# A change to a kernel

A Trainium2 kernel in raw Bass. Each change is traced through the code before it is run; then its result is given, and at the end why.

## The inputs

From the reference program:

~~~python
kernel_name = 'mk_gnn_resnorm_d4_gnn_r32_5fd1a9'
~~~

The reference program's inputs, by name, type and shape:

~~~text
x: float32 [3125, 64]
src: int32 [53125]
dst: int32 [53125]
edge_attr_8: float32 [53125, 8]
edge_type_16: int32 [53125]
edge_type_9: int32 [53125]
L0_gnn_W1: float32 [136, 64]
L0_gnn_b1: float32 [64]
L0_gnn_W2: float32 [64, 64]
L0_gnn_b2: float32 [64]
L1_gnn_weights: float32 [3, 18, 64, 64]
L1_gnn_biases: float32 [3, 18, 64]
L2_gnn_weight: float32 [16, 64, 64]
L3_gnn_W1: float32 [64, 64]
L3_gnn_a1s: float32 [64]
L3_gnn_a1d: float32 [64]
L3_gnn_b1: float32 [64]
L3_gnn_W2: float32 [64, 64]
L3_gnn_a2s: float32 [64]
L3_gnn_a2d: float32 [64]
L3_gnn_b2: float32 [64]
L3_gnn_W3: float32 [64, 64]
L3_gnn_a3s: float32 [64]
L3_gnn_a3d: float32 [64]
L3_gnn_b3: float32 [64]
~~~

## The kernel

This version passes the check below. Parts that the changes do not touch are left out, as marked.

~~~python
import concourse.bass as bass
from concourse import mybir
from contextlib import ExitStack
N, F, E, NREL, NTYPE = 3125, 64, 53125, 9, 16
P = 128
BLOCKS = -(-N // P)
NP_ = BLOCKS * P
TILES = -(-E // P)
EP = TILES * P
STEPS = TILES + BLOCKS - 1
TROW = TILES // 4
SROW = STEPS // 4
GS = 4
GROUPS = STEPS // GS
# ... lines 15 to 21 stand in the diff
EPS = 1e-5
def gnn_kernel(nc, x, ints, attr_t, w0_pq, w0_attr, w0_out, w1, w2, w3, w3_t, a3, b3, out):
    fp32, bf16, i32 = mybir.dt.float32, mybir.dt.bfloat16, mybir.dt.int32
    ALU, ACT, AX = mybir.AluOpType, mybir.ActivationFunctionType, mybir.AxisListType
    ds = bass.ds
    src_rows = nc.dram_tensor("src_rows", [NP_, F], fp32).ap()
# ... lines 28 to 33 stand in the diff
        def sb(name, shape, dt=fp32):
            return ctx.enter_context(nc.sbuf_tensor(name, shape, dt))
        sems = {}
        def S(name):
            if name not in sems:
                sems[name] = ctx.enter_context(nc.semaphore(name))
            return sems[name]
# ... lines 41 to 43 left out
        def carve(cols):
            a = arena[:, at[0]:at[0] + cols]
            at[0] += cols
            assert at[0] <= STEPS * P // 2
            return a
        ints_sb = carve(4 * 512).bitcast(i32)
        edge_f = carve(4 * 512)
# ... lines 51 to 76 stand in the diff
        ones = sb("ones", [P, P])
        tile_no = sb("tile_no", [TROW, 4])
        node_base = sb("node_base", [P, BLOCKS])
        small = sb("small", [P, 64])
        node_loc = sb("node_loc", [P, STEPS])
        src_lo = sb("src_lo", [P, STEPS], bf16)
# ... lines 83 to 104 stand in the diff
        scan = sb("scan", [SROW, 512])
# ... lines 106 to 111 left out
        w3_sb = sb("w3_sb", [F, F + 2])
# ... lines 113 to 121 stand in the diff
            return c25[:, n * BLOCKS:(n + k) * BLOCKS]
        LAYERS = ["l0", "l2", "g0", "g1", "g2"]
        XG = [min(4, BLOCKS - 4 * q) for q in range(-(-BLOCKS // 4))]
        def pipeline(eng, iteration, lag):
            for k in range(RING):
                iteration(0, k)
            with eng.Fori(1, OUTER) as o:
                for k in range(RING):
                    iteration(o, k)
            for k in range(lag):
# ... lines 132 to 146 stand in the diff
                eng.wait_ge(sem, value)
        block = ctx.enter_context(nc.Block())
        @block.sync
# ... lines 150 to 157 stand in the diff
            sp.wait_ge(S("p_staged"), len(XG))
            sp.dma_start(src_rows.rearrange("(b p) f -> p b f", p=P),
                         xv(node_h[:, 0:BLOCKS * F])).then_inc(S("l0_table"), 16)
            sp.wait_ge(S("keys_staged"), 1)
            sp.dma_start(keys[0:1, :], small[0:1, 0:1]).then_inc(S("keys_out"), 16)
            sp.dma_start(keys[1:STEPS * P + 1, :].rearrange("(q f) o -> q (f o)", q=SROW),
                         scan[:, :]).then_inc(S("keys_out"), 16)
            sp.dma_start(seg_max[STEPS * P:STEPS * P + 1, :], small[0:1, 1:2]).then_inc(S("keys_out"), 16)
# ... lines 166 to 178 stand in the diff
                sp.wait_ge(S("rel_staged_v"), b + 1)
                sp.wait_ge(S("rel_staged_a"), b + 1)
# ... lines 181 to 183 left out
            for n in range(3):
                if n:
                    sp.wait_ge(S("weights_free"), n)
                sp.dma_start(w3_sb[:, 0:F], w3[n]).then_inc(S("w3_in"), 16)
                sp.dma_start(w3T_sb[:, :], w3_t[n]).then_inc(S("w3_in"), 16)
                sp.dma_start(a3_sb[:, :], a3[n]).then_inc(S("w3_in"), 16)
                if n:
                    sp.wait_ge(S("gat_done"), n)
                sp.dma_start(b3_sb[:, :], b3[n].to_broadcast([P, F]))\
                  .then_inc(S("b3_in"), 16)
                sp.wait_ge(S("gat_h"), (n + 1) * len(XG))
                sp.dma_start(gat_rows[n].rearrange("(b p) f -> p b f", p=P),
                             xv(node_h[:, :], F + 2)[:, :, 0:F]).then_inc(S("gat_table"), 16)
                sp.wait_ge(S("gat_scanned"), n + 1)
                sp.dma_start(seg_max[0:STEPS * P, :].rearrange("(q f) o -> q (f o)", q=SROW),
                             scan[:, :]).then_inc(S("seg_max_out"), 16)
            sp.wait_ge(S("ln_done"), 4)
            full = N // P
            sp.dma_start(out[0:full * P, :].rearrange("(b p) f -> p b f", p=P),
                         xv(X[:, 0:full * F])).then_inc(S("out_done"), 16)
            sp.dma_start(out[full * P:N, :], X[0:N - full * P, full * F:BLOCKS * F]).then_inc(S("out_done"), 16)
# ... lines 205 to 211 stand in the diff
            pool.iota(tile_no[:, :], [[1, 4]], base=0, channel_multiplier=4,
                      allow_small_or_imprecise_dtypes=True)
            pool.iota(node_base[:, :], [[P, BLOCKS]], base=-1, channel_multiplier=0,
                      allow_small_or_imprecise_dtypes=True)
# ... lines 216 to 221 left out
            for m in (ident, ident_bf):
                pool.affine_select(out=m[:, :], in_=m[:, :], compare_op=ALU.not_equal, fill=1.0,
                                   base=0, pattern=[[-1, P]], channel_multiplier=1)
            pool.affine_select(out=next_row, in_=next_row, compare_op=ALU.not_equal,
                               fill=1.0, base=1, pattern=[[-1, TROW]], channel_multiplier=1)
# ... lines 227 to 242 stand in the diff
            pool.memset(carry[:, :], -BIG).then_inc(S("presets"), 1)
            def gathers(li, table, freed, before=0):
                def group(o, k):
                    reached(pool, S(freed), before + (o - 1) * RING + k + 1)
                    if not isinstance(o, int):
                        pool.sem_inc(S("slot_free"), 1)
                        pool.wait_ge(S("idx_staged"), li * (GROUPS + 1) + 2 + (o - 1) * RING + k)
                        pool.sem_inc(S("slot_free"), 1)
                    for s in range(GS):
                        c = k * GS + s
                        pool.indirect_dma_start(
                            rows_ring[:, c * GW:c * GW + F], None, table,
                            bass.IndirectOffsetOnAxis(ap=idx_ring[:, c:c + 1], axis=0))\
                            .then_inc(S(f"rows_in{k}"), 16)
                pool.wait_ge(S("idx_staged"), li * (GROUPS + 1) + 1)
                for k in range(RING):
                    group(0, k)
                return group
            def rest(group):
                with pool.Fori(1, OUTER) as o:
                    for k in range(RING):
                        group(o, k)
# ... lines 265 to 276 stand in the diff
                pool.wait_ge(S("seg_max_out"), 16 * (n + 1))
# ... lines 278 to 284 left out
        def _(act):
            A = nc.scalar
# ... lines 287 to 295 left out
            def first_indices(idx):
                A.activation(idx_ring[:, :], idx[:, 0:RING * GS], ACT.Copy).then_inc(S("idx_staged"), 1)
            def next_indices(idx, o, k, lag, li):
                g, kk = o * RING + k - lag, (k - lag) % RING
                act.wait_ge(S(f"rows_in{kk}"), 64 * (li * OUTER + o + (k - lag) // RING + 1))
                A.activation(idx_ring[:, kk * GS:(kk + 1) * GS], idx[:, ds((g + RING) * GS, GS)], ACT.Copy)\
                    .then_inc(S("idx_staged"), 1)
            act.wait_ge(S("presets"), 1)
            copy_XT(0)
            for q, nb in enumerate(XG):
                act.wait_ge(S("q_read"), q + 1)
# ... lines 307 to 312 stand in the diff
                if live(o, k, 0):
# ... lines 314 to 330 stand in the diff
                    .then_inc(S("sum_T"), 1)
# ... lines 332 to 335 left out
            for b in range(BLOCKS):
# ... lines 337 to 339 left out
                A.activation(rel_stage[:, (b % 2) * 1024 + 512:(b % 2 + 1) * 1024],
                             bank(2 + (b % 2) * 2 + 1), ACT.Copy).then_inc(S("rel_staged_a"), 1)
            first_indices(rel_idx)
            def l2(o, k):
                if live(o, k, 0):
# ... lines 345 to 349 left out
                    act.wait_ge(S("l2_srcT_psum"), g + 1)
# ... lines 351 to 359 stand in the diff
                act.wait_ge(S("gat_wa_psum"), n + 1)
                A.activation(w3_sb[:, F:F + 2], bank(7, 0, 2, F), ACT.Copy).then_inc(S("gat_wa"), 1)
                for q, nb in enumerate(XG):
                    act.wait_ge(S("gat_h_psum"), n * len(XG) + q + 1)
# ... lines 364 to 368 left out
                A.activation(col(8), col(7), ACT.Exp).then_inc(S("gat_self_w"), 1)
                def gat(o, k, n=n, before=n * GROUPS):
                    if live(o, k, 0):
# ... lines 372 to 379 stand in the diff
                        w = wtmp[:, 24 + kk % 2 * GS:24 + kk % 2 * GS + GS]
                        reached(act, S("gat_scaled"), before + g - 1)
                        A.activation(w, wtmp[:, 16 + kk % 2 * GS:16 + kk % 2 * GS + GS], ACT.Exp)\
# ... lines 383 to 397 stand in the diff
            V = nc.vector
            n_linked = [0]
            def link(ins):
                n_linked[0] += 1
                ins.then_inc(S("dve_chain"), 1)
                dve.wait_ge(S("dve_chain"), n_linked[0])
# ... lines 404 to 431 left out
            blk, tmp, vld = sf[:, 0:STEPS], sf[:, STEPS:2 * STEPS], sf[:, 2 * STEPS:3 * STEPS]
            V.tensor_copy(tile_row[:, FRONT:FRONT + STEPS], bank(2, 0, STEPS, 1))
            V.tensor_copy(src_idx[:, 0:STEPS], bank(4, 0, STEPS))
# ... lines 435 to 443 stand in the diff
            link(V.tensor_scalar(tmp, node_loc[:, :], 0.0, None, ALU.is_ge))
            link(V.scalar_tensor_tensor(out=vld, in0=node_loc[:, :], scalar=float(P), in1=tmp,
# ... lines 446 to 453 left out
            for q, nb in enumerate(XG):
                dve.wait_ge(S("pq_psum"), q + 1)
                V.tensor_copy(xv(nA[:, q * 4 * F:(q * 4 + nb) * F]),
                              xv(bank(2 + q % 2, 0, nb * P), P)[:, :, F:2 * F]).then_inc(S("q_read"), 1)
            dve.wait_ge(S("q_read"), len(XG))
            qv = q_parts.rearrange("p (b a f) -> p b a f", a=3, f=F)
            link(V.tensor_copy(qv[:, :, 0, :], xv(nA[:, :])))
            link(V.tensor_tensor(xv(nB[:, :]), xv(nA[:, :]), qv[:, :, 0, :], ALU.subtract))
# ... lines 462 to 496 stand in the diff
                        iota_bf[:, 0:P].unsqueeze(1).to_broadcast([P, GS, P]),
                        src_lo[:, ds(g * GS, GS)].unsqueeze(2).to_broadcast([P, GS, P]), ALU.is_equal)
                    V.tensor_tensor(
                        bucket_hot[:, k % 2 * GS * 226:(k % 2 + 1) * GS * 226].rearrange("p (s c) -> p s c", s=GS),
# ... lines 501 to 521 stand in the diff
            link(V.tensor_scalar(col(10), col(10), 1.0, None, ALU.max))
# ... lines 523 to 585 left out
            V.memset(acc[:, :], 0.0).then_inc(S("arena_free"), 1)
            dve.wait_ge(S("arena_free"), 1)
            def l2(o, k):
                if live(o, k, 0):
# ... lines 590 to 592 left out
                    V.tensor_tensor(
                        hot_T[:, k % 2 * 512:k % 2 * 512 + 512].rearrange("p (s c) -> p s c", s=GS),
# ... lines 595 to 603 stand in the diff
                link(V.tensor_copy(dst(0), value))
                link(V.tensor_tensor(rest, value, dst(0), ALU.subtract))
# ... lines 606 to 608 left out
            for n in range(3):
                dve.wait_ge(S("gat_h"), (n + 1) * len(XG))
# ... lines 611 to 616 left out
                def pick(o, k, before=n * GROUPS):
                    if live(o, k, 0):
                        g = o * RING + k
# ... lines 620 to 626 stand in the diff
                        V.tensor_tensor(pv, pv, bank(4 + k % 2, 0, 100).rearrange("p (s c) -> p s c", s=GS),
                                        ALU.mult).then_inc(S("gat_p1"), 1)
                        dve.wait_ge(S("gat_p1"), 2 * (before + g) + 2)
# ... lines 630 to 633 left out
                V.tensor_tensor_scan(scan[:, :], seg_start[:, :], bank(6, 0, 512, SROW), -BIG,
                                     ALU.add, ALU.max).then_inc(S("gat_scan1"), 1)
                dve.wait_ge(S("gat_tail_psum"), n + 1)
                V.tensor_tensor_scan(carry[:, 1:SROW + 1], row_start[:, :], bank(7, 0, SROW, 1), -BIG,
                                     ALU.add, ALU.max).then_inc(S("gat_carry"), 1)
# ... lines 639 to 654 left out
                def gat(o, k, before=n * GROUPS):
                    if live(o, k, 0):
                        g = o * RING + k
                        hots(g, k, "gat_summed", before).then_inc(S("gat_hots"), 1)
                    if live(o, k, 2):
                        g, kk = o * RING + k - 2, k - 2
                        dve.wait_ge(S("gat_expanded"), before + g + 1)
# ... lines 662 to 666 left out
                        dve.wait_ge(S("gat_z"), 2 * (before + g) + 1)
                        V.scalar_tensor_tensor(out=z, in0=z, scalar=0.2, in1=z, op0=ALU.mult, op1=ALU.max)\
                            .then_inc(S("gat_z"), 1)
# ... lines 670 to 678 stand in the diff
                link(V.tensor_tensor(xv(nB[:, :]), hv[:, :, 0:F], wide(8), ALU.mult))
# ... lines 680 to 688 left out
                if n < 2:
                    V.tensor_scalar(nA[:, :], nB[:, :], 0.0, None, ALU.max).then_inc(S("gat_done"), 1)
# ... lines 691 to 694 left out
        def _(pe):
            T = nc.tensor
# ... lines 697 to 716 left out
            for a in range(4):
                for j in range(4):
# ... lines 719 to 725 stand in the diff
                                sf[:, 3 * STEPS:4 * STEPS].rearrange("p (q j) -> p j q", j=4)[:, j, :],
                                ident[:, :])
            i.then_inc(S("keys_psum"), 1)
            for q, nb in enumerate(XG):
# ... lines 730 to 733 left out
                for s in range(nb):
                    b = 4 * q + s
# ... lines 736 to 766 stand in the diff
                    reached(pe, S("l0_pre"), g - 1)
                    pe.wait_ge(S(f"attr_in{kk % 5}"), 64 * (2 * o + kk // 5 + 1))
# ... lines 769 to 775 stand in the diff
                    i.then_inc(S("l0_expanded"), 1)
                if live(o, k, 0):
# ... lines 778 to 780 left out
                    for s in range(GS):
                        i = T.matmul(bank(6, 0, 226), src_hot[:, (k % 2 * GS + s) * P:(k % 2 * GS + s + 1) * P],
# ... lines 783 to 790 stand in the diff
            T.matmul(bank(7, 32, 32 + BLOCKS), ones[:, :], col(12), start=True, stop=True)\
# ... lines 792 to 828 left out
            pe.wait_ge(S("xT"), 3 * len(XG))
            for b in range(BLOCKS):
# ... lines 831 to 836 left out
# ... lines 837 to 846 stand in the diff
                    reached(pe, S("l2_srcT"), g - 1)
                    for s in range(GS):
# ... lines 849 to 855 stand in the diff
# ... lines 856 to 860 left out
                for q, nb in enumerate(XG):
                    pe.wait_ge(S("xT"), (3 + n) * len(XG) + q + 1)
                    if q >= 2:
                        pe.wait_ge(S("gat_h"), n * len(XG) + q - 1)
# ... lines 865 to 883 left out
                pe.wait_ge(S("gat_picked"), (n + 1) * GROUPS)
# ... lines 885 to 894 left out
# ... lines 895 to 903 stand in the diff
                        reached(pe, S("gat_logit"), before + g - 1)
# ... lines 905 to 910 left out
                    if live(o, k, 0):
# ... lines 912 to 918 stand in the diff
    f = lambda n: np.asarray(inputs[n])
    f32, i32 = np.float32, np.int32
# ... lines 921 to 951 left out
~~~

## The check

Each version is built for the chip and then run in the instruction-level simulator with its race detector on. The run must end, and the outputs must be finite and agree with the reference within bounds. A version can fail by a data race, a semaphore race, a deadlock, NaN or inf, wrong values, a read of memory that it has not written, or a refusal by the build. The simulator fills memory that was never written with NaN and refuses most reads of bytes that still belong to an earlier tile. The race detector takes semaphore waits and drains, with what follows from them, as order. Queue order serves between TensorE's matmuls and transposes, except in the row-tile case below; on another engine it does not order a compute instruction's write after an earlier compute instruction's read, whatever the distance. It also counts as data races, when nothing orders them, two engines on one PSUM bank and 32-partition quadrant, reads included; two matmuls from different row tiles of one tiling mode into one bank and quadrant; and two Pool instructions in which different Q7 cores both read or both write the same 16 partitions, the cores being counted from each operand's start partition. A wait on an engine's compute instruction covers its earlier compute instructions. Most reads of SBUF or PSUM bytes last written under another tensor's name are refused, padding included.

## Change 1, to the kernel above

~~~diff
--- before.py
+++ after.py
@@ -15,7 +15,7 @@
 RING = 10
 OUTER = GROUPS // RING
 SPAN = 5 * GS
-FRONT = 4 * GS
+FRONT = 8 * GS
 ACC0 = F + 1 + NREL
 GW = F + 1
 BIG = 1e30
@@ -28,6 +28,7 @@
     rel_rows = nc.dram_tensor("rel_rows", [NP_ * NTYPE, F], fp32).ap()
     gat_rows = [nc.dram_tensor(f"gat_rows{n}", [NP_, F], fp32).ap() for n in range(3)]
     keys = nc.dram_tensor("keys", [STEPS * P + 1, 1], fp32).ap()
+    attr_parts = nc.dram_tensor("attr_parts", [3 * 8, EP], bf16).ap()
     seg_max = nc.dram_tensor("seg_max", [STEPS * P + 1, 1], fp32).ap()
     ctx = ExitStack()
     with ctx:
@@ -51,26 +52,30 @@
         step_of_tile = carve(4 * STEPS)
         itmp = carve(4 * 512).bitcast(i32)
         q_parts = carve(BLOCKS * 3 * F // 2).bitcast(bf16)
-        attr_ring = carve(5 * GS * P)
+        attr_ring = carve(5 * GS * P // 2).bitcast(bf16)
         w1_sb = carve(2 * NREL * F)
         w2_sb = carve(NTYPE * F)
-        relprod = carve(2 * 2 * NREL * F)
-        rel_stage = carve(2 * NTYPE * F)
+        work = carve(2 * 2 * NREL * F + 2 * NTYPE * F)
+        relprod = work[:, 0:4 * NREL * F]
+        rel_stage = work[:, 4 * NREL * F:]
+        attr_half = work[:, 0:EP // 32]
+        attr_split = work[:, EP // 32:EP // 32 * 5 // 2].bitcast(bf16)
         src_hot = carve(2 * GS * P // 2).bitcast(bf16)
         bucket_hot = carve(2 * GS * 226 // 2).bitcast(bf16)
         w0_pq_sb = carve(2 * F)
         w0_attr_sb = carve(F)
+        w0_attr_parts = carve(3 * F // 2).bitcast(bf16)
         w0_out_sb = carve(F)
         sf = carve(4 * STEPS)
         type9 = carve(STEPS)
         bucket = carve(STEPS // 2).bitcast(bf16)
         tile_row = carve(FRONT + STEPS + SPAN)[0:1, :].bitcast(i32)
         counts = carve(BLOCKS * 2 * NREL)
-        pre = carve(2 * GS * F)
         upper = carve(P)
         next_row = carve(TROW)[0:TROW, :]
-        zero_bf = carve(113).bitcast(bf16)
-        iota = sb("iota", [P, STEPS])
+        iota = carve(STEPS)
+        lane = sb("lane", [P, P])
+        zero_bf = sb("zero_bf", [P, GS * ACC0], bf16)
         iota_bf = sb("iota_bf", [P, 226], bf16)
         ident = sb("ident", [P, P])
         ident_bf = sb("ident_bf", [P, P], bf16)
@@ -83,22 +88,25 @@
         src_hi = sb("src_hi", [P, STEPS])
         src_idx = sb("src_idx", [P, STEPS + RING * GS], i32)
         rel_idx = sb("rel_idx", [P, STEPS + RING * GS], i32)
+        slot_row = sb("slot_row", [1, FRONT + STEPS + SPAN], i32)
+        first_row = sb("first_row", [1, 8 + GROUPS + 8], i32)
         block_row = sb("block_row", [1, FRONT + STEPS + SPAN], i32)
         seg_start = sb("seg_start", [SROW, 512])
         row_start = sb("row_start", [1, SROW])
         end_idx = sb("end_idx", [P, BLOCKS], i32)
         X = sb("X", [P, BLOCKS * F])
-        XT = sb("XT", [F + 1, NP_])
-        acc = sb("acc", [P, BLOCKS * ACC0])
+        xt_area = sb("xt_area", [P, NP_])
+        XT = xt_area[0:F + 1, :]
+        parts = xt_area[:, :].bitcast(bf16)
+        acc = sb("acc", [P, (BLOCKS + GS - 1) * ACC0])
         node_h = sb("node_h", [P, BLOCKS * (F + 2)])
         nA = sb("nA", [P, BLOCKS * F])
         nB = sb("nB", [P, BLOCKS * F])
         c25 = sb("c25", [P, 16 * BLOCKS])
         idx_ring = sb("idx_ring", [P, RING * GS], i32)
         rows_ring = sb("rows_ring", [P, RING * GS * GW])
-        hot_ring = sb("hot_ring", [P, 5 * GS * P])
+        hot_ring = sb("hot_ring", [P, RING * GS * P], bf16)
         hot_T = sb("hot_T", [P, 2 * GS * P], bf16)
-        msg_ring = sb("msg_ring", [P, 5 * GS * ACC0])
         as_edge = sb("as_edge", [P, STEPS])
         picked = sb("picked", [P, 2 * GS * BLOCKS])
         wtmp = sb("wtmp", [P, 4 * 2 * GS])
@@ -113,9 +121,19 @@
         w3T_sb = sb("w3T_sb", [F, F])
         a3_sb = sb("a3_sb", [F, 2])
         b3_sb = sb("b3_sb", [P, F])
+        node_loc_bf = sb("node_loc_bf", [P, STEPS], bf16)
         PS = ctx.enter_context(nc.psum_tensor("PS", [P, 8 * 512], fp32))
         def bank(n, a=0, b=512, p=P):
             return PS[0:p, n * 512 + a:n * 512 + b]
+        def part(k, a, w=ACC0):
+            v = parts[:, k % 5 * GS * 3 * ACC0:(k % 5 + 1) * GS * 3 * ACC0]
+            return v.rearrange("p (s a f) -> p s a f", s=GS, a=3)[:, :, a, 0:w]
+        def rows_in_slot(k, w=F):
+            v = rows_ring[:, k % RING * GS * GW:(k % RING + 1) * GS * GW]
+            return v.rearrange("p (s f) -> p s f", f=GW)[:, :, 0:w]
+        def scaled_rows(k):
+            v = nB[:, k % 5 * GS * GW:(k % 5 + 1) * GS * GW]
+            return v.rearrange("p (s f) -> p s f", f=GW)
         def xv(t, w=F):
             return t.rearrange("p (b f) -> p b f", f=w)
         def col(n, k=1):
@@ -132,15 +150,15 @@
                 iteration(OUTER, k)
         def live(o, k, lag):
             return not isinstance(o, int) or 0 <= o * RING + k - lag < GROUPS
-        def row_values(row, engine, most):
+        def row_values(row, engine, most, per=GS, front=FRONT):
             held = {}
             def values(o, k, lag):
                 if k % 5 == 0:
                     held["now"] = nc.values_load_multi_w_load_instructions(
-                        row[0:1, ds((o * RING + k - lag) * GS + FRONT, SPAN)], engines=[engine],
+                        row[0:1, ds((o * RING + k - lag) * per + front, 5 * per)], engines=[engine],
                         min_val=0, max_val=most,
                         skip_runtime_bounds_check_because="tile and block numbers by construction")[1]
-                return held["now"][k % 5 * GS:k % 5 * GS + GS]
+                return held["now"][k % 5 * per:(k % 5 + 1) * per]
             return values
         def reached(eng, sem, value):
             if not isinstance(value, int) or value > 0:
@@ -150,8 +168,12 @@
         def _(sp):
             sp.dma_start(ints_sb[0:TROW, :].rearrange("q (a f) -> q a f", a=4),
                          ints.rearrange("a (q f) -> q a f", q=TROW)).then_inc(S("ints_in"), 16)
+            halves = attr_t.rearrange("a (q f) -> (a q) f", q=16).rearrange("p (h f) -> p h f", h=2)
+            scratch = attr_parts.rearrange("(a r) (q f) -> (r q) a f", a=3, q=16)
+            sp.dma_start(attr_half, halves[:, 0, :]).then_inc(S("attr_half_in"), 16)
             sp.dma_start(xv(X[:, :]), x.rearrange("(b p) f -> p b f", p=P)).then_inc(S("x_in"), 16)
             for dst, s in ((w0_pq_sb[0:F + 1, :], w0_pq), (w0_attr_sb[0:8, :], w0_attr),
+                           (w0_attr_sb[8:16, :], w0_attr), (w0_attr_sb[16:24, :], w0_attr),
                            (w0_out_sb[0:F + 1, :], w0_out), (w1_sb[0:F + 1, :], w1[2]),
                            (w2_sb[0:F, :], w2)):
                 sp.dma_start(dst, s).then_inc(S("w_in"), 16)
@@ -166,13 +188,22 @@
             sp.wait_ge(S("keys_out"), 48)
             sp.dma_start(seg_start[:, :], keys[0:STEPS * P, :].rearrange("(q f) o -> q (f o)", q=SROW))\
               .then_inc(S("prev_key"), 16)
+            for h in range(2):
+                sp.wait_ge(S("attr_split"), h + 1)
+                w = EP // 32
+                sp.dma_start(scratch[:, :, h * w:(h + 1) * w],
+                             attr_split.rearrange("p (a f) -> p a f", a=3)).then_inc(S("attr_out"), 16)
+                if h == 0:
+                    sp.wait_ge(S("attr_out"), 16)
+                    sp.dma_start(attr_half, halves[:, 1, :]).then_inc(S("attr_half_in"), 16)
+            sp.wait_ge(S("attr_out"), 32)
             tile_of = row_values(tile_row, mybir.EngineType.SP, TILES - 1)
             def attrs(o, k):
                 tiles = tile_of(o, k, 0)
                 reached(sp, S("l0_expanded"), o * RING + k - 4)
                 for s in range(GS):
-                    sp.dma_start(attr_ring[0:8, (k % 5 * GS + s) * P:(k % 5 * GS + s + 1) * P],
-                                 attr_t[:, ds(tiles[s] * P, P)]).then_inc(S(f"attr_in{k % 5}"), 16)
+                    sp.dma_start(attr_ring[0:24, (k % 5 * GS + s) * P:(k % 5 * GS + s + 1) * P],
+                                 attr_parts[:, ds(tiles[s] * P, P)]).then_inc(S(f"attr_in{k % 5}"), 16)
             sp.wait_ge(S("steps_ready"), 1)
             pipeline(sp, attrs, 0)
             for b in range(BLOCKS):
@@ -205,7 +236,9 @@
             sp.wait_ge(S("out_done"), 32)
         @block.gpsimd
         def _(pool):
-            pool.iota(iota[:, :], [[1, STEPS]], base=0, channel_multiplier=0,
+            pool.iota(iota, [[1, STEPS]], base=0, channel_multiplier=0,
+                      allow_small_or_imprecise_dtypes=True)
+            pool.iota(lane[:, :], [[1, P]], base=0, channel_multiplier=0,
                       allow_small_or_imprecise_dtypes=True)
             pool.iota(iota_bf[:, :], [[1, 226]], base=0, channel_multiplier=0,
                       allow_small_or_imprecise_dtypes=True)
@@ -227,16 +260,17 @@
             pool.affine_select(out=upper[:, :], in_=upper[:, :], compare_op=ALU.is_ge, fill=0.0,
                                base=0, pattern=[[1, P]], channel_multiplier=-1).then_inc(S("consts"), 1)
             pool.wait_ge(S("consts"), 1)
-            pool.memset(XT[F:F + 1, :], 1.0).then_inc(S("row_of_ones"), 1)
+            pool.memset(xt_area[F:F + 1, :], 1.0).then_inc(S("row_of_ones"), 1)
             pool.wait_ge(S("row_of_ones"), 1)
-            pool.memset(msg_ring[:, :], 1.0)
             pool.memset(rows_ring[:, :], 1.0)
             pool.memset(zero_bf[:, :], 0.0)
             pool.memset(src_idx[:, STEPS:], 0)
             pool.memset(rel_idx[:, STEPS:], 0)
-            for row in (block_row, tile_row):
+            for row in (block_row, tile_row, slot_row):
                 pool.memset(row[:, 0:FRONT], 0)
                 pool.memset(row[:, FRONT + STEPS:], 0)
+            pool.memset(first_row[:, 0:8], 0)
+            pool.memset(first_row[:, 8 + GROUPS:], 0)
             pool.memset(small[:, 0:1], -1.0)
             pool.memset(small[:, 1:2], -BIG)
             pool.memset(small[:, 2:3], EPS)
@@ -265,12 +299,16 @@
             pool.wait_ge(S("presets"), 1)
             pool.wait_ge(S("steps_ready"), 1)
             pool.wait_ge(S("l0_table"), 16)
+            pool.wait_ge(S("pq_psum"), len(XG))
+            for k in range(5):
+                pool.memset(part(k, 0)[:, :, F:F + 1], 1.0)
+            pool.memset(small[:, 3:4], 0.0).then_inc(S("count_column"), 1)
             rest(gathers(0, src_rows, "l0_pre"))
             pool.wait_ge(S("out0_psum"), 4)
-            pool.memset(XT[F:F + 1, :], 1.0).then_inc(S("row_of_ones"), 1)
+            pool.memset(xt_area[F:F + 1, :], 1.0).then_inc(S("row_of_ones"), 1)
             pool.wait_ge(S("l2_table0"), 16 * (BLOCKS - BLOCKS // 2))
             pool.wait_ge(S("l2_table1"), 16 * (BLOCKS // 2))
-            rest(gathers(1, rel_rows, "l2_summed"))
+            rest(gathers(1, rel_rows, "l2_parts"))
             for n in range(3):
                 pool.wait_ge(S("gat_table"), 16 * (n + 1))
                 parts = gathers(2 + n, gat_rows[n], "gat_scaled", n * GROUPS)
@@ -307,6 +345,18 @@
                 A.activation(xv(node_h[:, q * 4 * F:(q * 4 + nb) * F]),
                              xv(bank(2 + q % 2, 0, nb * P), P)[:, :, 0:F], ACT.Copy)\
                     .then_inc(S("p_staged"), 1)
+            def first_part(layer, k, lag, value, before, g, func=ACT.Copy, w=F):
+                reached(act, S(f"{layer}_summed"), before + g - 4)
+                A.activation(part(k - lag, 0, w), value, func).then_inc(S(f"{layer}_part0"), 1)
+            def second_part(layer, k, lag, rest, before, g, w=F):
+                act.wait_ge(S(f"{layer}_rest"), before + g + 1)
+                A.activation(part(k - lag, 1, w), rest, ACT.Copy).then_inc(S(f"{layer}_part1"), 1)
+            w = EP // 32
+            for h in range(2):
+                act.wait_ge(S("attr_half_in"), 16 * (h + 1))
+                A.activation(attr_split[:, 0:w], attr_half, ACT.Copy).then_inc(S("attr_part0"), 1)
+                act.wait_ge(S("attr_rest"), h + 1)
+                A.activation(attr_split[:, w:2 * w], attr_half, ACT.Copy).then_inc(S("attr_part1"), 1)
             act.wait_ge(S("steps_ready"), 1)
             first_indices(src_idx)
             def l0(o, k):
@@ -314,17 +364,16 @@
                     g = o * RING + k
                     act.wait_ge(S("l0_hotT_psum"), g + 1)
                     reached(act, S("l0_expanded"), g - 1)
-                    A.activation(hot_T[:, k % 2 * 512:k % 2 * 512 + 512], bank(k % 2), ACT.Copy)\
-                        .then_inc(S("l0_hotT"), 1)
+                    A.activation(hot_T[:, k % 2 * 512:k % 2 * 512 + 512],
+                                 bank(k % 2).bitcast(bf16)[:, 0:512], ACT.Copy).then_inc(S("l0_hotT"), 1)
                 if live(o, k, 2):
-                    g, kk = o * RING + k - 2, k - 2
+                    g = o * RING + k - 2
                     act.wait_ge(S("l0_pre"), g + 1)
-                    reached(act, S("l0_summed"), g - 4)
-                    A.activation(xv(msg_ring[:, kk % 5 * GS * ACC0:(kk % 5 + 1) * GS * ACC0], ACC0)[:, :, 0:F],
-                                 xv(pre[:, kk % 2 * 256:kk % 2 * 256 + 256]), ACT.Relu)\
-                        .then_inc(S("l0_msg"), 1)
+                    first_part("l0", k, 2, xv(nB[:, (k - 2) % 5 * 256:(k - 2) % 5 * 256 + 256]), 0, g, ACT.Relu)
                     next_indices(src_idx, o, k, 2, 0)
-            pipeline(act, l0, 2)
+                if live(o, k, 3):
+                    second_part("l0", k, 3, xv(nB[:, (k - 3) % 5 * 256:(k - 3) % 5 * 256 + 256]), 0, o * RING + k - 3)
+            pipeline(act, l0, 3)
             for q, nb in enumerate(XG):
                 act.wait_ge(S("sum_T_psum"), q + 1)
                 A.activation(XT[0:F + 1, q * 512:q * 512 + nb * P], bank(q % 2, 0, nb * P, F + 1), ACT.Copy)\
@@ -351,9 +400,12 @@
                     A.activation(src_hot_T[:, ds(g * GS * P, GS * P)],
                                  bank(k % 2).bitcast(bf16)[:, 0:GS * P], ACT.Copy)\
                         .then_inc(S("l2_srcT"), 1)
-                if live(o, k, 1):
-                    next_indices(rel_idx, o, k, 1, 1)
-            pipeline(act, l2, 1)
+                if live(o, k, 2):
+                    next_indices(rel_idx, o, k, 2, 1)
+                    first_part("l2", k, 2, rows_in_slot(k - 2), 0, o * RING + k - 2)
+                if live(o, k, 3):
+                    second_part("l2", k, 3, rows_in_slot(k - 3), 0, o * RING + k - 3)
+            pipeline(act, l2, 3)
             ln_sqrt(2)
             for n in range(3):
                 copy_XT(3 + n)
@@ -372,8 +424,8 @@
                         g = o * RING + k
                         act.wait_ge(S("gat_hotT_psum"), before + g + 1)
                         reached(act, S("gat_expanded"), before + g - 1)
-                        A.activation(hot_T[:, k % 2 * 512:k % 2 * 512 + 512], bank(k % 2), ACT.Copy)\
-                            .then_inc(S("gat_hotT"), 1)
+                        A.activation(hot_T[:, k % 2 * 512:k % 2 * 512 + 512],
+                                     bank(k % 2).bitcast(bf16)[:, 0:512], ACT.Copy).then_inc(S("gat_hotT"), 1)
                     if live(o, k, 2):
                         g, kk = o * RING + k - 2, k - 2
                         act.wait_ge(S("gat_logit"), before + g + 1)
@@ -383,15 +435,17 @@
                             .then_inc(S("gat_weight"), 1)
                         act.wait_ge(S("gat_weight"), before + g + 1)
                         act.wait_ge(S(f"rows_in{kk % RING}"), 64 * ((2 + n) * OUTER + o + kk // RING + 1))
-                        reached(act, S("gat_summed"), before + g - 4)
+                        reached(act, S("gat_parts"), before + g - 4)
                         for s in range(GS):
-                            c, m = kk % RING * GS + s, kk % 5 * GS + s
-                            i = A.activation(msg_ring[:, m * ACC0:m * ACC0 + GW],
-                                             rows_ring[:, c * GW:(c + 1) * GW], ACT.Copy,
-                                             scale=w[:, s:s + 1])
+                            i = A.activation(scaled_rows(kk)[:, s, :], rows_in_slot(kk, GW)[:, s, :],
+                                             ACT.Copy, scale=w[:, s:s + 1])
                         i.then_inc(S("gat_scaled"), 1)
                         next_indices(src_idx, o, k, 2, 2 + n)
-                pipeline(act, gat, 2)
+                        act.wait_ge(S("gat_scaled"), before + g + 1)
+                        first_part("gat", k, 2, scaled_rows(kk), before, g, w=GW)
+                    if live(o, k, 3):
+                        second_part("gat", k, 3, scaled_rows(k - 3), before, o * RING + k - 3, w=GW)
+                pipeline(act, gat, 3)
             ln_sqrt(3)
         @block.vector
         def _(dve):
@@ -435,9 +489,16 @@
             V.tensor_copy(rel_idx[:, 0:STEPS], bank(5, 0, STEPS))
             V.tensor_copy(type9[:, :], bank(6, 0, STEPS))
             link(V.tensor_tensor(blk, iota[:, :], bank(2, 0, STEPS), ALU.subtract))
-            V.tensor_copy(block_row[:, FRONT:FRONT + STEPS], blk[0:1, :]).then_inc(S("steps_ready"), 1)
+            V.tensor_copy(block_row[:, FRONT:FRONT + STEPS], blk[0:1, :])
+            first_of = blk[0:1, :].rearrange("p (g s) -> p g s", s=GS)[:, :, 0]
+            V.tensor_copy(first_row[:, 8:8 + GROUPS], first_of)
+            V.tensor_tensor(slot_row[:, FRONT:FRONT + STEPS].rearrange("p (g s) -> p g s", s=GS),
+                            blk[0:1, :].rearrange("p (g s) -> p g s", s=GS),
+                            first_of.unsqueeze(2).to_broadcast([1, GROUPS, GS]), ALU.subtract)\
+                .then_inc(S("steps_ready"), 1)
             link(V.scalar_tensor_tensor(out=node_loc[:, :], in0=blk, scalar=-float(P),
                                         in1=bank(3, 0, STEPS), op0=ALU.mult, op1=ALU.add))
+            V.tensor_scalar(node_loc_bf[:, :], node_loc[:, :], -1.0, float(P), ALU.max, ALU.min)
             hi_i, lo_i = itmp[:, 0:STEPS], itmp[:, STEPS:2 * STEPS]
             V.tensor_scalar(hi_i, src_idx[:, 0:STEPS], 7, None, ALU.arith_shift_right)
             V.tensor_scalar(lo_i, src_idx[:, 0:STEPS], P - 1, None, ALU.bitwise_and)
@@ -462,35 +523,55 @@
             link(V.tensor_copy(qv[:, :, 1, :], xv(nB[:, :])))
             link(V.tensor_tensor(xv(nA[:, :]), xv(nB[:, :]), qv[:, :, 1, :], ALU.subtract))
             V.tensor_copy(qv[:, :, 2, :], xv(nA[:, :])).then_inc(S("q_parts"), 1)
+            w = EP // 32
+            for h in range(2):
+                dve.wait_ge(S("attr_part0"), h + 1)
+                V.tensor_tensor(attr_half, attr_half, attr_split[:, 0:w], ALU.subtract).then_inc(S("attr_rest"), 1)
+                dve.wait_ge(S("attr_part1"), h + 1)
+                V.tensor_tensor(attr_split[:, 2 * w:3 * w], attr_half, attr_split[:, w:2 * w], ALU.subtract)\
+                    .then_inc(S("attr_split"), 1)
+            dve.wait_ge(S("w_in"), 16 * 7)
+            wp = lambda a: w0_attr_parts[0:24, a * F:(a + 1) * F]
+            w_all = w0_attr_sb[0:24, :]
+            link(V.tensor_copy(wp(0), w_all))
+            link(V.tensor_tensor(w_all, w_all, wp(0), ALU.subtract))
+            link(V.tensor_copy(wp(1), w_all))
+            V.tensor_tensor(wp(2), w_all, wp(1), ALU.subtract).then_inc(S("w0_attr_ready"), 1)
             dve.wait_ge(S("keys_psum"), 1)
             V.tensor_copy(scan[:, :], bank(6, 0, 512, SROW)).then_inc(S("keys_staged"), 1)
             link(V.memset(acc[:, :], 0.0))
             def hots(g, k, sumw, before=0):
-                reached(dve, S(sumw), before + g - 4)
+                reached(dve, S(sumw), before + g - 9)
                 return V.tensor_tensor(
-                    hot_ring[:, k % 5 * 512:k % 5 * 512 + 512].rearrange("p (s c) -> p s c", s=GS),
-                    iota[:, 0:P].unsqueeze(1).to_broadcast([P, GS, P]),
-                    node_loc[:, ds(g * GS, GS)].unsqueeze(2).to_broadcast([P, GS, P]), ALU.is_equal)
-            block_of = row_values(block_row, mybir.EngineType.DVE, BLOCKS - 1)
-            def add_sums(layer, o, k, lag, w, before=0):
-                bs = block_of(o, k, lag)
-                if not live(o, k, lag):
+                    hot_ring[:, k * 512:(k + 1) * 512].rearrange("p (s c) -> p s c", s=GS),
+                    iota_bf[:, 0:P].unsqueeze(1).to_broadcast([P, GS, P]),
+                    node_loc_bf[:, ds(g * GS, GS)].unsqueeze(2).to_broadcast([P, GS, P]), ALU.is_equal)
+            def rest_of(layer, k, lag, value, before, g, relu=False, w=F):
+                dve.wait_ge(S(f"{layer}_part0"), before + g + 1)
+                if relu:
+                    i = V.scalar_tensor_tensor(out=value, in0=value, scalar=0.0, in1=part(k - lag, 0, w),
+                                               op0=ALU.max, op1=ALU.subtract)
+                else:
+                    i = V.tensor_tensor(value, value, part(k - lag, 0, w), ALU.subtract)
+                i.then_inc(S(f"{layer}_rest"), 1)
+            def third_part(layer, k, lag, rest, before, g, w=F):
+                dve.wait_ge(S(f"{layer}_part1"), before + g + 1)
+                V.tensor_tensor(part(k - lag, 2, w), rest, part(k - lag, 1, w), ALU.subtract)\
+                    .then_inc(S(f"{layer}_parts"), 1)
+            first_block = row_values(first_row, mybir.EngineType.DVE, BLOCKS - 1, 1, 8)
+            def add_sums(layer, o, k, w, before=0):
+                b, = first_block(o, k, 6)
+                if not live(o, k, 6):
                     return
-                g, kk = o * RING + k - lag, k - lag
+                g, kk = o * RING + k - 6, k - 6
                 dve.wait_ge(S(f"{layer}_summed"), before + g + 1)
-                for s in range(GS):
-                    reached(dve, S(f"{layer}_added"), (before + g) * GS + s)
-                    a = acc[:, ds(bs[s] * w, w)]
-                    V.tensor_tensor(a, a, bank(4 + kk % 2, s * w, (s + 1) * w), ALU.add)\
-                        .then_inc(S(f"{layer}_added"), 1)
+                reached(dve, S(f"{layer}_added"), before + g)
+                a = acc[:, ds(b * w, GS * w)]
+                V.tensor_tensor(a, a, bank(4 + kk % 2, 0, GS * w), ALU.add).then_inc(S(f"{layer}_added"), 1)
             def l0(o, k):
                 if live(o, k, 0):
                     g = o * RING + k
                     hots(g, k, "l0_summed")
-                    V.tensor_tensor(
-                        xv(msg_ring[:, k % 5 * GS * ACC0:(k % 5 + 1) * GS * ACC0], ACC0)[:, :, F + 1:ACC0],
-                        iota[:, 0:NREL].unsqueeze(1).to_broadcast([P, GS, NREL]),
-                        type9[:, ds(g * GS, GS)].unsqueeze(2).to_broadcast([P, GS, NREL]), ALU.is_equal)
                     reached(dve, S("l0_counted"), g - 1)
                     V.tensor_tensor(
                         src_hot[:, k % 2 * 512:k % 2 * 512 + 512].rearrange("p (s c) -> p s c", s=GS),
@@ -501,21 +582,30 @@
                         iota_bf[:, :].unsqueeze(1).to_broadcast([P, GS, 226]),
                         bucket[:, ds(g * GS, GS)].unsqueeze(2).to_broadcast([P, GS, 226]), ALU.is_equal)\
                         .then_inc(S("l0_hots"), 1)
+                if live(o, k, 3):
+                    kk = (k - 3) % 5
+                    rest_of("l0", k, 3, xv(nB[:, kk * 256:kk * 256 + 256]), 0, o * RING + k - 3, relu=True)
                 if live(o, k, 2):
                     g, kk = o * RING + k - 2, k - 2
                     dve.wait_ge(S(f"rows_in{kk % RING}"), 64 * (o + kk // RING + 1))
                     dve.wait_ge(S("l0_expanded"), g + 1)
-                    reached(dve, S("l0_msg"), g - 1)
-                    r = kk % RING * GS * GW
-                    V.tensor_tensor(xv(pre[:, kk % 2 * 256:kk % 2 * 256 + 256]),
-                                    xv(rows_ring[:, r:r + GS * GW], GW)[:, :, 0:F],
+                    reached(dve, S("l0_parts"), g - 4)
+                    V.tensor_tensor(xv(nB[:, kk % 5 * 256:kk % 5 * 256 + 256]), rows_in_slot(kk),
                                     xv(bank(2 + kk % 2, 0, 256)), ALU.add).then_inc(S("l0_pre"), 1)
-                add_sums("l0", o, k, 4, ACC0)
-            pipeline(dve, l0, 4)
-            dve.wait_ge(S("l0_added"), STEPS)
+                    reached(dve, S("l0_summed"), g - 4)
+                    V.tensor_tensor(part(kk, 0)[:, :, F + 1:ACC0],
+                                    lane[:, 0:NREL].unsqueeze(1).to_broadcast([P, GS, NREL]),
+                                    type9[:, ds(g * GS, GS)].unsqueeze(2).to_broadcast([P, GS, NREL]),
+                                    ALU.is_equal)
+                if live(o, k, 4):
+                    kk = (k - 4) % 5
+                    third_part("l0", k, 4, xv(nB[:, kk * 256:kk * 256 + 256]), 0, o * RING + k - 4)
+                add_sums("l0", o, k, ACC0)
+            pipeline(dve, l0, 6)
+            dve.wait_ge(S("l0_added"), GROUPS)
             dve.wait_ge(S("src_counts"), 1)
             cv = xv(counts[:, :], 2 * NREL)
-            av = xv(acc[:, :], ACC0)
+            av = xv(acc[:, 0:BLOCKS * ACC0], ACC0)
             V.tensor_copy(cv[:, :, 0:NREL], xv(bank(6, 0, BLOCKS * NREL), NREL))
             link(V.tensor_copy(cv[:, :, NREL:], av[:, :, F + 1:]))
             link(V.tensor_reduce(col(10), cv, axis=AX.X, op=ALU.add))
@@ -595,9 +685,13 @@
                         iota_bf[:, 0:P].unsqueeze(1).to_broadcast([P, GS, P]),
                         src_lo[:, ds(g * GS, GS)].unsqueeze(2).to_broadcast([P, GS, P]), ALU.is_equal)\
                         .then_inc(S("l2_hots"), 1)
-                add_sums("l2", o, k, 3, F)
-            pipeline(dve, l2, 3)
-            dve.wait_ge(S("l2_added"), STEPS)
+                if live(o, k, 3):
+                    rest_of("l2", k, 3, rows_in_slot(k - 3), 0, o * RING + k - 3)
+                if live(o, k, 4):
+                    third_part("l2", k, 4, rows_in_slot(k - 4), 0, o * RING + k - 4)
+                add_sums("l2", o, k, F)
+            pipeline(dve, l2, 6)
+            dve.wait_ge(S("l2_added"), GROUPS)
             link(V.tensor_tensor(nA[:, :], X[:, :], acc[:, 0:BLOCKS * F], ALU.add))
             layer_norm(2)
             def split3(dst, value, rest):
@@ -620,7 +714,7 @@
                         dve.wait_ge(S("gat_as_psum"), before + g + 1)
                         reached(dve, S("gat_picked"), before + g - 1)
                         pv = picked[:, k % 2 * 100:k % 2 * 100 + 100].rearrange("p (s c) -> p s c", s=GS)
-                        V.tensor_tensor(pv, iota[:, 0:BLOCKS].unsqueeze(1).to_broadcast([P, GS, BLOCKS]),
+                        V.tensor_tensor(pv, lane[:, 0:BLOCKS].unsqueeze(1).to_broadcast([P, GS, BLOCKS]),
                                         src_hi[:, ds(g * GS, GS)].unsqueeze(2).to_broadcast([P, GS, BLOCKS]),
                                         ALU.is_equal).then_inc(S("gat_p1"), 1)
                         dve.wait_ge(S("gat_p1"), 2 * (before + g) + 1)
@@ -670,9 +764,13 @@
                         dve.wait_ge(S("gat_z"), 2 * (before + g) + 2)
                         V.tensor_tensor(wtmp[:, 16 + kk % 2 * GS:16 + kk % 2 * GS + GS], z, ev[:, :, 1],
                                         ALU.subtract).then_inc(S("gat_logit"), 1)
-                    add_sums("gat", o, k, 4, GW, before)
-                pipeline(dve, gat, 4)
-                dve.wait_ge(S("gat_added"), (n + 1) * STEPS)
+                    if live(o, k, 3):
+                        rest_of("gat", k, 3, scaled_rows(k - 3), before, o * RING + k - 3, w=GW)
+                    if live(o, k, 4):
+                        third_part("gat", k, 4, scaled_rows(k - 4), before, o * RING + k - 4, w=GW)
+                    add_sums("gat", o, k, GW, before)
+                pipeline(dve, gat, 6)
+                dve.wait_ge(S("gat_added"), (n + 1) * GROUPS)
                 dve.wait_ge(S("gat_self_w"), n + 1)
                 sv = acc[:, 0:BLOCKS * GW].rearrange("p (b f) -> p b f", f=GW)
                 wide = lambda c: col(c).unsqueeze(2).to_broadcast([P, BLOCKS, F])
@@ -719,7 +817,7 @@
                     i = T.matmul(bank(3 + a, 0, STEPS), edge_f[0:TROW, a * 512 + j * P:a * 512 + (j + 1) * P],
                                  step_of_tile[0:TROW, j * STEPS:(j + 1) * STEPS], start=j == 0, stop=j == 3)
                 i.then_inc(S("step_psum"), 1)
-            pe.wait_ge(S("w_in"), 80)
+            pe.wait_ge(S("w_in"), 16 * 7)
             pe.wait_ge(S("dst_step"), 1)
             for j in range(4):
                 i = T.transpose(bank(6, j * P, (j + 1) * P, SROW),
@@ -736,31 +834,44 @@
                     i = T.matmul(bank(2 + q % 2, s * P, (s + 1) * P), XT[:, b * P:(b + 1) * P],
                                  w0_pq_sb[0:F + 1, :], start=True, stop=True)
                 i.then_inc(S("pq_psum"), 1)
-            def sums(layer, o, k, lag, w, rows, before=0):
-                g, kk = o * RING + k - lag, k - lag
-                reached(pe, S(f"{layer}_added"), (before + g - 1) * GS)
+            def sums(layer, o, k, w, values_w, before=0):
+                slots = slot_of(o, k, 5)
+                if not live(o, k, 5):
+                    return
+                g, kk = o * RING + k - 5, k - 5
+                pe.wait_ge(S(f"{layer}_parts"), before + g + 1)
+                reached(pe, S(f"{layer}_added"), before + g - 1)
+                b = 4 + kk % 2
                 for s in range(GS):
-                    h = (kk % 5 * GS + s) * P
-                    i = T.matmul(bank(4 + kk % 2, s * w, (s + 1) * w), hot_ring[:, h:h + P],
-                                 rows(kk, s), start=True, stop=True)
+                    h = (kk % RING * GS + s) * P
+                    if s == 0:
+                        T.matmul(bank(b, 0, GS * w), hot_ring[:, h:h + P], zero_bf[:, 0:GS * w], start=True,
+                                 stop=False, skip_group_check=True)
+                    for a in range(3):
+                        n_cols = w if a == 0 else values_w
+                        i = T.matmul(PS[:, ds(slots[s] * w + b * 512, n_cols)], hot_ring[:, h:h + P],
+                                     part(kk, a, n_cols)[:, s, :], start=False,
+                                     stop=s == GS - 1 and a == 2, skip_group_check=True)
                 i.then_inc(S(f"{layer}_summed"), 1)
             def transpose_hots(layer, k, g, before=0):
                 reached(pe, S(f"{layer}_hotT"), before + g - 1)
                 for s in range(GS):
-                    h = (k % 5 * GS + s) * P
-                    i = T.transpose(bank(k % 2, s * P, (s + 1) * P), hot_ring[:, h:h + P], ident[:, :])
+                    h = (k * GS + s) * P
+                    i = T.transpose(bank(k % 2).bitcast(bf16)[:, s * P:(s + 1) * P], hot_ring[:, h:h + P],
+                                    ident_bf[:, :])
                 i.then_inc(S(f"{layer}_hotT_psum"), 1)
+            slot_of = row_values(slot_row, mybir.EngineType.PE, GS - 1)
             block_of = row_values(block_row, mybir.EngineType.PE, BLOCKS - 1)
             pe.wait_ge(S("q_parts"), 1)
             pe.wait_ge(S("steps_ready"), 1)
             pe.wait_ge(S("keys_staged"), 1)
-            T.matmul(bank(6, 0, 226), ident_bf[:, :], zero_bf[:, :], start=True, stop=False,
+            pe.wait_ge(S("w0_attr_ready"), 1)
+            pe.wait_ge(S("count_column"), 1)
+            T.matmul(bank(6, 0, 226), ident_bf[:, :], zero_bf[:, 0:226], start=True, stop=False,
                      skip_group_check=True)
             def l0(o, k):
                 bs = block_of(o, k, 1)
-                if live(o, k, 3):
-                    pe.wait_ge(S("l0_msg"), o * RING + k - 2)
-                    sums("l0", o, k, 3, ACC0, lambda kk, s: msg_ring[:, (kk % 5 * GS + s) * ACC0:(kk % 5 * GS + s + 1) * ACC0])
+                sums("l0", o, k, ACC0, F)
                 if live(o, k, 1):
                     g, kk = o * RING + k - 1, k - 1
                     pe.wait_ge(S("l0_hotT"), g + 1)
@@ -769,7 +880,9 @@
                     for s in range(GS):
                         ps = bank(2 + kk % 2, s * F, (s + 1) * F)
                         e = (kk % 5 * GS + s) * P
-                        T.matmul(ps, attr_ring[0:8, e:e + P], w0_attr_sb[0:8, :], start=True, stop=False)
+                        for a in range(3):
+                            T.matmul(ps, attr_ring[0:24, e:e + P], w0_attr_parts[0:24, a * F:(a + 1) * F],
+                                     start=a == 0, stop=False)
                         for a in range(3):
                             i = T.matmul(ps, hot_T[:, (kk % 2 * GS + s) * P:(kk % 2 * GS + s + 1) * P],
                                          q_parts[:, ds(bs[s] * (3 * F) + a * F, F)], start=False, stop=a == 2)
@@ -783,8 +896,8 @@
                                      bucket_hot[:, (k % 2 * GS + s) * 226:(k % 2 * GS + s + 1) * 226],
                                      start=False, stop=False, skip_group_check=True)
                     i.then_inc(S("l0_counted"), 1)
-            pipeline(pe, l0, 3)
-            T.matmul(bank(6, 0, 226), ident_bf[:, :], zero_bf[:, :], start=False, stop=True,
+            pipeline(pe, l0, 5)
+            T.matmul(bank(6, 0, 226), ident_bf[:, :], zero_bf[:, 0:226], start=False, stop=True,
                      skip_group_check=True).then_inc(S("src_counts"), 1)
             pe.wait_ge(S("degree"), 1)
             T.matmul(bank(7, 0, BLOCKS), upper[:, :], col(12), start=True, stop=True)
@@ -837,10 +950,7 @@
                 i.then_inc(S("rel_psum"), 1)
             pe.wait_ge(S("arena_free"), 1)
             def l2(o, k):
-                if live(o, k, 2):
-                    kk = k - 2
-                    pe.wait_ge(S(f"rows_in{kk % RING}"), 64 * (OUTER + o + kk // RING + 1))
-                    sums("l2", o, k, 2, F, lambda kk, s: rows_ring[:, (kk % RING * GS + s) * GW:(kk % RING * GS + s) * GW + F])
+                sums("l2", o, k, F, F)
                 if live(o, k, 0):
                     g = o * RING + k
                     pe.wait_ge(S("l2_hots"), g + 1)
@@ -849,7 +959,7 @@
                         i = T.transpose(bank(k % 2).bitcast(bf16)[:, s * P:(s + 1) * P],
                                         hot_T[:, (k % 2 * GS + s) * P:(k % 2 * GS + s + 1) * P], ident_bf[:, :])
                     i.then_inc(S("l2_srcT_psum"), 1)
-            pipeline(pe, l2, 2)
+            pipeline(pe, l2, 5)
             pe.wait_ge(S("l2_srcT"), GROUPS)
             for n in range(3):
                 pe.wait_ge(S("w3_in"), 48 * (n + 1))
@@ -895,9 +1005,7 @@
                 pe.wait_ge(S("gat_adm_parts"), n + 1)
                 def gat(o, k, before=n * GROUPS):
                     bs = block_of(o, k, 1)
-                    if live(o, k, 3):
-                        pe.wait_ge(S("gat_scaled"), before + o * RING + k - 2)
-                        sums("gat", o, k, 3, GW, lambda kk, s: msg_ring[:, (kk % 5 * GS + s) * ACC0:(kk % 5 * GS + s) * ACC0 + GW], before)
+                    sums("gat", o, k, GW, GW, before)
                     if live(o, k, 1):
                         g, kk = o * RING + k - 1, k - 1
                         pe.wait_ge(S("gat_hotT"), before + g + 1)
@@ -912,7 +1020,7 @@
                         g = o * RING + k
                         pe.wait_ge(S("gat_hots"), before + g + 1)
                         transpose_hots("gat", k, g, before)
-                pipeline(pe, gat, 3)
+                pipeline(pe, gat, 5)
 _INS = ["x", "ints", "attr_t", "w0_pq", "w0_attr", "w0_out", "w1", "w2", "w3", "w3_t", "a3", "b3"]
 def laid_out(inputs):
     import numpy as np
~~~

### Trace

1. Inventory in diff order.
   - `FRONT` goes from 16 to 32. `attr_parts` [24, EP] appears in DRAM.
   - Arena: `attr_ring` becomes bf16. `work` holds `relprod`/`rel_stage` and, earlier, `attr_half`/`attr_split`. `w0_attr_parts` is new, `iota` moves in, and `pre` goes.
   - SBUF: `lane`, `slot_row`, `first_row` and `node_loc_bf` are new. `zero_bf` is widened, `xt_area` holds both `XT` and `parts`, `acc` is 28 blocks wide, `hot_ring` is 10 slots of bf16, and `msg_ring` goes.
   - Helpers: `part`, `rows_in_slot`, `scaled_rows`, and `row_values` with `per`/`front`.
   - SP: half load of attributes, extra weight loads, the `attr_split`/`attr_out` loop, and 24-row ring loads.
   - Pool: `lane`, row presets, count column, and a new free semaphore `l2_parts`.
   - ACT: `first_part`, `second_part`, and the attribute split.
   - DVE: block rows, the attribute split, `w0_attr_parts`, `rest_of`/`third_part`, and one add per group.
   - PE: zero matmul plus three matmuls per step at `slots[s]`, bf16 transposes of hots, and lag 5.

2. Constants: BLOCKS 25, TILES 416, EP 53248, STEPS 440, GROUPS 110, RING 10, OUTER 11. Arena columns after the change: 2048+2048+1760+2048+2400+1280+1152+1024+4352+512+904+128+64+96+64+1760+440+220+492+450+128+104+440 = 23914, under the assert's 28160. `attr_half` is columns 0..1664 of `work` and `attr_split` is 1664..4160, i.e. 4992 bf16 = 3*1664, inside 4352.

3. SBUF total. The printed tensors after the change come to 208852 bytes per partition. The Trainium skill gives about 208 KiB usable, 212992 bytes, and a few tensors stand in left-out lines. The same printed list before the change: remove `lane` 512, `zero_bf` 592, `slot_row` 1968, `first_row` 504, 888 of `acc`, `node_loc_bf` 880 and 64 of `block_row`; add `iota` 1760 and `msg_ring` 5920. That gives 211124. The new version is 2272 bytes smaller, with the left-out lines unchanged, so it fits where the old one did.

4. Dynamic rows. `slot_of` at lag 5, o=0, k=0 starts at -20+32=12. At o=11, k=0 it covers 452..472 of 492. `block_of` at lag 1, o=11, k=0 covers 468..488. `first_block` starts at -6+8=2 and ends at 109+8+5=122 of 126. Steps advance either the tile or the block, so `slots` stay within 0..3 and the highest PSUM column is 3*74+74=296. `acc` at block 24 ends at 28*74, its exact width. All of these are in bounds.

5. PSUM accumulation. The first matmul, `start=True` over `GS * w` columns, clears the bank's bits and sets them for those columns. The later `start=False` matmuls then add. One group is open per bank 4 or 5, and DVE's read waits for `_summed`. PE's reuse waits for `_added` >= before+g-1, which is group g-2 of the same bank. The order is closed.

6. Do `parts` overwrite `XT` while it is read? In l0 the Pool waits `pq_psum` 7 before the count column, and PE waits `count_column` before its l0 pipeline. DVE's writes follow `l0_expanded`. Column F is written by Pool, 0..F by ACT, and F+1..74 by DVE before `third_part`. In l2, `first_part` follows `rows_in`, which follows the tables built from the rel matmuls. Both uses are ordered.

7. Steady l0 loop, iteration g. PE `sums` for g-5 needs `l0_parts` from DVE iteration g-1. That needs `part1` for g-5 from ACT iteration g-2, which needs `rest` for g-5 from DVE iteration g-2, which needs `part0` from ACT iteration g-3. The indices fall at each hop, so there is no cycle here. `hots` waits for summed group g-10, the former owner of its slot.

8. Attribute staging, first trip. SP issues `attr_half` half 0 near its start, so `attr_half_in` reaches 16. ACT h=0 writes part 0, DVE h=0 subtracts (`attr_rest` 1), ACT writes part 1, and DVE writes part 2 with `attr_split` 1. Each hand-over has its wait.

9. Attribute staging, second trip. Who supplies `attr_half_in` 32? Only SP's `sp.dma_start(attr_half, halves[:, 1, :])`, inside the `for h in range(2)` loop placed after the `prev_key` DMA. Earlier in SP's program stand `sp.wait_ge(S("keys_staged"), 1)`, the key DMAs and `sp.wait_ge(S("keys_out"), 48)`. SP therefore cannot issue half 1 until `keys_staged` is 1.

10. Who raises `keys_staged`? The printed increment is DVE's `V.tensor_copy(scan[:, :], bank(6, 0, 512, SROW)).then_inc(S("keys_staged"), 1)`. In the diff it stands after the whole new DVE attribute loop and the `wp` block. That loop at h=1 executes `dve.wait_ge(S("attr_part0"), 2)`.

11. Who raises `attr_part0` to 2? ACT at h=1, after `act.wait_ge(S("attr_half_in"), 32)`. The chain closes: DVE waits for ACT, ACT waits for SP's second half load, SP waits for `keys_staged`, and DVE raises that only after its own wait. Could `keys_staged` come from elsewhere? It gates the store of `scan` as keys, and the copy that fills `scan` is this DVE instruction. PE only waits for it. The values are fixed and no schedule avoids the cycle.

12. Is there an escape by early issue? Waits on one sequencer are taken in program order, and the key copy is behind the blocked wait on DVE's own stream. The first `attr_half` DMA gives only 16. The cycle is certain.

13. Remaining places. `w_in` is 7 DMAs, matching `16 * 7`. Bf16 transposes write a bf16 view of banks 0 and 1 with `ident_bf`. `hots` compares integers up to 128, exact in bf16. PE now holds 20 slot and 20 block registers at once; the Trainium skill does not give a register count. Left-out lines might still use `iota` after the arena is reused; that is not visible.

14. Weighing. Every printed access checked before that point is ordered and in bounds. The four-step wait cycle over `keys_staged`, `attr_half_in` 32 and `attr_part0` 2 is met before the first edge layer starts, on every schedule. The forecast is a deadlock.

Verdict before the run: it deadlocks (chance of passing: 3 in 100).

### Result

The version deadlocked.

~~~text
DeadlockException: Deadlock detected!
simulate(): machine quiescent with 22 timeline(s) still parked — deadlock:
  core 0 I-10437: parked on SemWait { wait: SyncWait { sync_type: semaphore, id: 106, ant_name: Some("keys_staged"), wait_mode: sem_ge_imm, wait_value: Some(1), wait_reg: None }, receive_overhead_ns: 12 }
  core 0 I-2792: parked on SemWait { wait: SyncWait { sync_type: semaphore, id: 101, ant_name: Some("attr_half_in"), wait_mode: sem_ge_imm, wait_value: Some(32), wait_reg: None }, receive_overhead_ns: 8 }
  core 0 I-5348: parked on SemWait { wait: SyncWait { sync_type: semaphore, id: 158, ant_name: Some("attr_part0"), wait_mode: sem_ge_imm, wait_value: Some(2), wait_reg: None }, receive_overhead_ns: 7 }
[cut]
~~~

## Trying a fix

Steps 9 to 11 found this cycle. In the message I-10437 waits for `keys_staged` 1, I-2792 for `attr_half_in` 32 and I-5348 for `attr_part0` 2; the rest is cut. Staging the keys before the attribute loop on DVE breaks it.

~~~diff
--- before.py
+++ after.py
@@ -524,4 +524,6 @@
             link(V.tensor_tensor(xv(nA[:, :]), xv(nB[:, :]), qv[:, :, 1, :], ALU.subtract))
             V.tensor_copy(qv[:, :, 2, :], xv(nA[:, :])).then_inc(S("q_parts"), 1)
+            dve.wait_ge(S("keys_psum"), 1)
+            V.tensor_copy(scan[:, :], bank(6, 0, 512, SROW)).then_inc(S("keys_staged"), 1)
             w = EP // 32
             for h in range(2):
@@ -538,6 +540,4 @@
             link(V.tensor_copy(wp(1), w_all))
             V.tensor_tensor(wp(2), w_all, wp(1), ALU.subtract).then_inc(S("w0_attr_ready"), 1)
-            dve.wait_ge(S("keys_psum"), 1)
-            V.tensor_copy(scan[:, :], bank(6, 0, 512, SROW)).then_inc(S("keys_staged"), 1)
             link(V.memset(acc[:, :], 0.0))
             def hots(g, k, sumw, before=0):
~~~

PE raises `keys_psum` before the `pq_psum` matmuls that DVE has already waited for, so the moved copy needs nothing from the attribute loop. SP can then store the keys, take `attr_split` 1 and load the second half. No memory or count changes. The deadlock hid every layer after it: a left-out use of `iota` or of column 3 of `small`, or a race over `parts`, could still show. The printed waits there look closed. Chance of passing: 70 in 100.

The patched version passed the check.

The run confirms that moving the copy cures the wait cycle, and no second fault showed in the layers behind it; the patched version was not run on a chip. The two hunks are one move. It adds no wait, and the attribute split stays whole.

## Why change 1 failed

The rule comes from the code: a semaphore increment behind a wait in the same engine's program does not happen until that wait is met. Before the change no attribute loop preceded the key copy, so nothing DVE did before it needed SP's later work. A chip would hang too (not run). The Trainium skill's page on debugging hangs names an unsatisfiable set of semaphore waits as a cause.

The trace in hindsight. The forecast was right, and steps 9 to 11 decided it.

Step 7 is false in "The indices fall at each hop": the hop from `part1` to `rest` stays at g-2 (ACT iteration g-2 to DVE iteration g-2). The other hops fall, and DVE's `rest_of` there needs only ACT iteration g-3.

Step 14's "four-step wait cycle" fits only as a count of the four clauses in step 11: there are three waits, on SP, ACT and DVE, over the three semaphores it names.

Step 3 recounts to 208852 and 211124 bytes only with an arena of 112640 bytes, whose declaration is left out. The patched version settles its fit, and the register and `iota` doubts of step 13, for this check. The trace named no second fault, and the run showed none.

To carry over. When a wait is inserted ahead of an existing signal on one engine, as by a staged loop, list the waits that other engines must pass before they can meet it, and check that none needs, directly or through another engine, a signal now behind it.
